# A change to a kernel

A Trainium2 kernel in raw Bass. Each change is traced through the code before it is run; then its result is given, and at the end why.

## The inputs

From the reference program:

~~~python
kernel_name = 'mk_decoder_postln_d1_seqx_r8_4dee4f'
~~~

The reference program's inputs, by name, type and shape:

~~~text
x: float32 [16, 56, 128]
ctx_768: float32 [16, 1500, 96]
L0_attn_in_proj_w: float32 [128, 288]
L0_attn_conv_w: float32 [4, 1, 288]
L0_attn_conv_b: float32 [288]
L0_attn_theta: float32 [1, 1, 32, 4, 4]
L0_attn_decay_slopes: float32 [28]
L0_attn_anchor_slopes: float32 [4]
L0_attn_score_scale: float32 [32]
L0_attn_deriv_logits: float32 [3]
L0_attn_norm_scale: float32 [32]
L0_attn_W_re: float32 [16, 4]
L0_attn_W_im: float32 [16, 4]
L0_attn_out_proj_w: float32 [128, 128]
L0_xattn_Wq: float32 [128, 128]
L0_xattn_bq: float32 [128]
L0_xattn_Wk: float32 [96, 128]
L0_xattn_bk: float32 [128]
L0_xattn_Wv: float32 [96, 128]
L0_xattn_bv: float32 [128]
L0_ffn_Wr: float32 [8, 128]
L0_ffn_br: float32 [8]
L0_ffn_W1: float32 [8, 512, 128]
L0_ffn_b1: float32 [8, 512]
L0_ffn_W2: float32 [8, 128, 512]
L0_ffn_b2: float32 [8, 128]
L0_ffn_gamma: float32 [128]
L0_ffn_beta: float32 [128]
~~~

## The kernel

This version passes the check below. Parts that the changes do not touch are left out, as marked.

~~~python
from contextlib import ExitStack
from math import log, pi, sqrt
import numpy as np
import concourse.bass as bass
from concourse import mybir
ALU = mybir.AluOpType
ACT = mybir.ActivationFunctionType
AX = mybir.AxisListType
F32 = mybir.dt.float32
F16 = mybir.dt.float16
U32 = mybir.dt.uint32
B, L, D = 16, 56, 128
K, H, M = 32, 4, 4
TAPS = 4
SK, DC = 1500, 96
E, F = 8, 512
T = B * L
HALVES = 2
HB = B // HALVES
HW = HB * L
PAIRS = B // 2
PT = 2 * L
PPH = PAIRS // HALVES
GAP = 64
GT = GAP + L
KP, KC = 125, 12
SN = 500
SB = SK // SN
FC = F // 128
HT = 128
WS = 16.0
MAGIC = 1.5 * 2.0 ** 23
LN_EPS = 1e-5
V_DOWN = 20
FIRST = [("w_in", 3 * D), ("conv_b", 3), ("theta", M), ("slope", 1), ("dist", L), ("score_scale", 1), ("deriv", 3)]
SMALL = [("norm_scale", 2 * M), ("w_ri", 2 * M * H), ("group_mask", D), ("ident", D), ("w_out", D), ("w_q", D), ("b_q", 1),
         ("w_k", DC + 1), ("w_v", D), ("w_r", E), ("b_r", E), ("gamma", D), ("beta", D), ("b_1", E * FC),
         ("b_2", D), ("iota", E)]
def places(names):
    at, n = {}, 0
    for name, width in names:
        at[name] = (n, n + width)
        n += width
    return at, n
class Own:
    def __init__(self, eng, sem):
        self.eng, self.sem, self.base, self.n = eng, sem, 0, 0
    def turn(self, base):
        self.base, self.n = base, 0
    def mark(self, ins):
        ins.then_inc(self.sem, 1)
        self.n += 1
        return self.base + self.n
    def need(self, value):
        self.eng.wait_ge(self.sem, value)
def decoder_kernel(nc, x_T, x_tok, ctx, ctx_T, first, conv_w, small, w_1, w_2, out):
    with ExitStack() as stack:
        def sb(name, shape, dt=F32):
            return stack.enter_context(nc.sbuf_tensor(name, shape, dt))
        def sem(name):
            return stack.enter_context(nc.semaphore(name))
        bank = stack.enter_context(nc.psum_tensor("bank", [128, 8, 512], F32))
# ... lines 63 to 67 left out
        def par(name, rows=128):
            a, b = at1[name] if name in at1 else at2[name]
            return (first_sb if name in at1 else small_sb)[0:rows, a:b]
# ... lines 71 to 75 left out
        reset = sb("reset", [128, M * HW])
# ... lines 77 to 84 left out
        x1 = sb("x1", [PT, PAIRS, D])
# ... lines 86 to 119 left out
        mv = sb("mv", [PT, PAIRS, 2])
        lnv = sb("lnv", [PT, PAIRS])
        rstd = sb("rstd", [PT, PAIRS])
# ... lines 123 to 131 left out
        hh = terms[:, 0:nh // 2].bitcast(F16).rearrange("p (s f j t) -> p s f j t", s=2, f=FC, j=PAIRS)
        hl = sums[:, 0:nh // 2].bitcast(F16).rearrange("p (s f j t) -> p s f j t", s=2, f=FC, j=PAIRS)
        carrier = sb("carrier", [128, 1])
        b1_now = sb("b1_now", [128, 2, FC])
        logit = sb("logit", [PT, PAIRS, E])
        top = sb("top", [PT, PAIRS, 8])
        topi = sb("topi", [PT, PAIRS, 8], U32)
        topf = sb("topf", [PT, PAIRS, 2])
        tsm = sb("tsm", [PT, 6, PAIRS])
        rw = sb("rw", [PT, PAIRS, E])
        rws = sb("rws", [PT, PAIRS, E])
        rwT = sb("rwT", [E, T])
        nmr = sb("nmr", [PT, PPH])
        acc = xtok
        s_in = sem("first_params_loaded")
        s_cw = [sem(f"conv_weights_loaded_{g}") for g in range(3)]
        s_xT = [sem(f"x_transposed_loaded_{c}") for c in range(HALVES)]
        s_par = sem("small_params_loaded")
        s_xtok = sem("x_tokens_loaded")
        s_ctx = [sem(f"ctx_loaded_{s}") for s in range(2)]
        s_ctxT = [sem(f"ctxT_loaded_{s}") for s in range(2)]
        s_w = [sem(f"expert_weights_loaded_{s}") for s in range(4)]
        s_cst = sem("constants_set")
        s_ones = sem("context_ones_set")
        s_convw = sem("conv_folded")
# ... lines 157 to 159 left out
        s_warm = sem("ones_for_warming")
# ... lines 161 to 184 left out
        own_v, own_a, own_g = sem("vector_own"), sem("scalar_own"), sem("gpsimd_own")
# ... lines 186 to 191 left out
        a_res, a_rstd, a_x2 = sem("attended_stats_ready"), sem("attend_rstd_ready"), sem("x2_ready")
        a_x2t, a_x2T, a_x2s = sem("x2_turned"), sem("x2T_ready"), sem("x2_split")
        m_wl = sem("expert_weights_split")
        m_log, m_logit, m_e = sem("logits_done"), sem("routing_dve"), sem("routing_exp")
        m_rw, m_rt, m_rwT = (sem("router_weights_ready"), sem("router_weights_turned"),
                              sem("router_weights_T_ready"))
        m_l1, m_relu, m_hl = sem("hidden_done"), sem("relu_done"), sem("hidden_split")
        m_b1, m_x2b = sem("b1_ready"), sem("x2_plus_beta_ready")
        m_l2, m_acc = sem("expert_out_done"), sem("expert_out_added")
        m_pad = sem("hidden_pads_set")
        mo_v = sem("vector_experts_own")
        f_bias = sem("final_bias_ready")
        f_var, f_rstd, f_out = sem("final_variance_ready"), sem("final_rstd_ready"), sem("final_ready")
        s_store = sem("stored")
        block = stack.enter_context(nc.Block())
        VALUE, GATE, SCORE = range(3)
        Z_ORDER = [(0, VALUE), (0, SCORE), (1, VALUE), (1, SCORE), (0, GATE), (1, GATE)]
        Z = {cg: n for n, cg in enumerate(Z_ORDER)}
        Y_BANK, SS_BANK, O_BANK, T_BANK = (6, 4), (7, 5), (3, 6), (6, 6)
        def part(e, n):
            return (n % FC, n // FC) if isinstance(e, int) and e == 0 else (n // HALVES, n % HALVES)
        C_EPS, C_HALFPI, C_FACTOR, C_ONE = range(4)
        @block.sync
        def _(sp_):
            sp_.dma_start(first_sb[:], first).then_inc(s_in, 16)
            def taps(g):
                sp_.dma_start(convw_sb[:, g].rearrange("p k n -> p (k n)"),
                              conv_w[g * TAPS * D:(g + 1) * TAPS * D].partition_broadcast(128)).then_inc(s_cw[g], 16)
            taps(VALUE)
            def tokens(c):
                sp_.dma_start(xpad[:, c * HB:(c + 1) * HB], x_T[:, c * HB:(c + 1) * HB]).then_inc(s_xT[c], 16)
            tokens(0)
            taps(SCORE)
            tokens(1)
            taps(GATE)
            sp_.dma_start(small_sb[:], small).then_inc(s_par, 16)
            sp_.dma_start(xtok[:], x_tok).then_inc(s_xtok, 16)
            def ctx_pair(i, s):
                for j in range(2):
                    sp_.dma_start(ctxT_slot[0:DC, s, j, :], ctx_T[2 * i + j]).then_inc(s_ctxT[s], 16)
            def ctx_rows(i, s):
                for j in range(2):
                    sp_.dma_start(ctx_slot[:, s, j],
                                  ctx[2 * i + j]).then_inc(s_ctx[s], 16)
            def load_w(which, e, s):
                src = (w_1, w_2)[which][e]
                sp_.dma_start(w_raw[:, s, which, :], src).then_inc(s_w[2 * which + s], 16)
            for s in range(2):
                ctx_pair(s, s)
                ctx_rows(s, s)
            for s in range(2):
                load_w(0, s, s)
                load_w(1, s, s)
            def next_ctx(i, s):
                sp_.wait_ge(a_s, i + 2)
                ctx_pair(i + 3, 1 - s)
                sp_.wait_ge(a_pv, i + 1)
                ctx_rows(i + 2, s)
            sp_.wait_ge(a_s, 1)
            ctx_pair(2, 0)
            with sp_.Fori(0, PAIRS // 2 - 2) as t:
                next_ctx(2 * t, 0)
                next_ctx(2 * t + 1, 1)
            next_ctx(PAIRS - 4, 0)
            sp_.wait_ge(a_pv, PAIRS - 2)
            ctx_rows(PAIRS - 1, 1)
            with sp_.Fori(0, E // 2 - 1) as t:
                for s in range(2):
                    for which in range(2):
                        sp_.wait_ge(m_wl, 4 * t + 2 * s + 1 + which)
                        load_w(which, 2 * t + s + 2, s)
            for half in range(HALVES):
                w = slice(half * PPH, (half + 1) * PPH)
                sp_.wait_ge(f_out, half + 1)
                sp_.dma_start(out[:, w, :], x1[:, w, :]).then_inc(s_store, 16)
            sp_.wait_ge(s_store, 16 * HALVES)
        @block.tensor
        def _(pe):
            def keep_warm(n):
                for _ in range(n):
                    mm = pe.matmul(bank[:, O_BANK[0], 0:HW // 2], reset[:, 0:D], reset[:, 0:HW // 2], start=True,
                                   stop=True)
                return mm
            pe.wait_ge(s_warm, 1)
            keep_warm(5).then_inc(s_warm, 1)
            for c, g in Z_ORDER:
                if g == VALUE:
                    pe.wait_ge(s_xT[c], 16)
                pe.wait_ge(s_convw, (VALUE, SCORE, GATE).index(g) + 1)
                for k in range(TAPS):
                    mm = pe.matmul(bank[:, Z[c, g], 0:HW], w_conv[:, g, k, :],
                                   xpad[:, HB * c:HB * (c + 1), k:k + L], start=(k == 0), stop=(k == TAPS - 1))
                mm.then_inc(s_z, 1)
            def group_sums(c, n):
                pe.wait_ge(s_blk, 1)
                pe.wait_ge(s_sum, 3 * c + 1 + n)
                if c and n == 0:
                    pe.wait_ge(s_gate, 2)
                for j in range(n * M, n * M + M):
                    mm = pe.matmul(bank[:, Y_BANK[c], 0:HW], w_blk[:, j, :], sums[:, j * HW:(j + 1) * HW],
                                   start=(j == 0), stop=(j == 2 * M - 1))
                mm.then_inc(s_y, 1)
            def group_squares(c, first, last):
                for j in range(first, last):
                    if j % M == 0:
                        pe.wait_ge(s_sq, 2 * c + 1 + j // M)
                    mm = pe.matmul(bank[:, SS_BANK[c], 0:HW], par("group_mask"), squares[:, j * HW:(j + 1) * HW],
                                   start=(j == 0), stop=(j == 2 * M - 1))
                if last == 2 * M:
                    mm.then_inc(s_ss, 1)
            def project_out(c):
                pe.wait_ge(s_yg, c + 1)
                for j in range(PPH):
                    mm = pe.matmul(bank[0:PT, O_BANK[c], j * D:(j + 1) * D], y_gated[:, c, j * PT:(j + 1) * PT],
                                   par("w_out"), start=True, stop=True)
                mm.then_inc(s_o, 1)
            def turn_x1(c):
                pe.wait_ge(s_x1, c + 1)
                for j in range(PPH):
                    mm = pe.transpose(bank[:, T_BANK[c], j * PT:(j + 1) * PT], x1[:, c * PPH + j, :],
                                      ident[0:PT, 0:PT])
                mm.then_inc(s_x1t, 1)
            group_sums(0, 0)
            group_squares(0, 0, M)
# ... lines 316 to 320 left out
            def query(i):
                pe.matmul(bank[:, 7, 0:PT], par("w_q"), x1T[:, bass.ds(i * PT, PT)],
                          start=True, stop=True).then_inc(a_q, 1)
            def query_keys(i):
                pe.wait_ge(a_qsb, i + 1)
                pe.matmul(bank[0:DC + 1, 7, 128:128 + PT], par("w_k"), q_sb[:], start=True, stop=True).then_inc(a_qk, 1)
            def scores(i, s, turn):
                pe.wait_ge(a_qksb, i + 1)
                pe.wait_ge(s_ctxT[s], turn)
                for j, rows in ((0, GAP), (1, L)):
                    for n in range(SB):
                        mm = pe.matmul(bank[j * GAP:j * GAP + rows, n, 0:SN], qk_sb[:, j * L:j * L + rows],
                                       ctxT_slot[:, s, j, n * SN:(n + 1) * SN], start=True, stop=True)
                mm.then_inc(a_s, 1)
            def turn_weights(s, third):
                for c in range(4 * third, 4 * third + 4):
                    mm = pe.transpose(bank[0:KP, 3 + third, (c % 4) * GT:(c % 4 + 1) * GT],
                                      exp_sb[s][:, c * KP:(c + 1) * KP], ident[0:GT, 0:GT])
                mm.then_inc(a_t, 1)
            def context_sum(i, s, turn):
                pe.wait_ge(a_et, 3 * i + 3)
                pe.wait_ge(s_ctx[s], turn)
                for j, rows in ((0, GAP), (1, L)):
                    for c in range(KC):
                        mm = pe.matmul(bank[j * GAP:j * GAP + rows, 6, 0:DC],
                                       expT_sb[:, c, j * GAP:j * GAP + rows], ctx_slot[:, s, j, c, :],
                                       start=(c == 0), stop=(c == KC - 1))
                mm.then_inc(a_pv, 1)
            def turn_sum(i):
                pe.wait_ge(a_u, i + 1)
                pe.transpose(bank[0:DC + 1, 7, 256:256 + GT], u_sb[:], ident[0:GT, 0:GT]).then_inc(a_ut, 1)
            def values(i):
                pe.wait_ge(a_utsb, i + 1)
                pe.matmul(bank[0:PT, 6, 128:128 + D], uT_sb[:], par("w_v", DC + 1), start=True,
                          stop=True).then_inc(a_r, 1)
            def turn_x2(i):
                pe.wait_ge(a_x2, i + 1)
                pe.transpose(bank[:, 7, 384:384 + PT], x2_now[:], ident[0:PT, 0:PT]).then_inc(a_x2t, 1)
            def attend_turn(i, s, ctxT_next, ctx_last, stage=2, more=True, last=False):
                pe.wait_ge(a_exp, i + 1)
                if not last:
# ... lines 362 to 404 left out
            attend_turn(1, 1, 64, 32, stage=1)
            with pe.Fori(1, PAIRS // 2 - 1) as t:
                attend_turn(2 * t, 0, 32 * t + 32, 32 * t)
                attend_turn(2 * t + 1, 1, 32 * t + 64, 32 * t + 32)
            attend_turn(PAIRS - 2, 0, 16 * PAIRS, 16 * PAIRS - 32, more=False)
            attend_turn(PAIRS - 1, 1, None, 16 * PAIRS, more=False, last=True)
            def hidden(e, s, n):
                f, c = part(e, n)
                for k, (w, x) in enumerate(((w1h, x2h), (w1h, x2l), (w1l, x2h))):
                    mm = pe.matmul(bank[:, n % 4, 0:HW], w[:, s, f * 128:(f + 1) * 128],
                                   x[:, c * HW:(c + 1) * HW], start=(k == 0), stop=(k == 2))
                mm.then_inc(m_l1, 1)
            def outs(e, s, n):
                half = n // 2
                if n == 0:
                    pe.wait_ge(m_wl, 2 * e + 2)
                    pe.wait_ge(m_hl, 8 * e + 8)
                if n % 2 == 0:
                    pe.wait_ge(m_acc, 2 * e + 1 + half)
                for i in (2 * n, 2 * n + 1):
                    j = i % PPH
                    for f in range(FC):
                        for k, (h_, w_) in enumerate(((hh, w2h), (hh, w2l), (hl, w2h))):
                            mm = pe.matmul(bank[:, 4 + 2 * s + half, j * D:(j + 1) * D], h_[:, s, f, i, :],
                                           w_[:, s, f, :], start=(f == 0 and k == 0), stop=(f == FC - 1 and k == 2))
                if n % 2:
                    mm.then_inc(m_l2, 1)
            def logits(i):
                return pe.matmul(bank[0:PT, 4, i * E:(i + 1) * E], x2T[:, i * PT:(i + 1) * PT], par("w_r"),
                                 start=True, stop=True)
            pe.wait_ge(m_wl, 1)
            pe.wait_ge(a_x2s, PAIRS)
            hidden(0, 0, 0)
            hidden(0, 0, 1)
            pe.wait_ge(a_vr, PAIRS - 1)
            context_sum(PAIRS - 1, 1, 16 * PAIRS)
            pe.wait_ge(a_x2T, PAIRS - 1)
            turn_x2(PAIRS - 2)
# ... lines 443 to 453 left out
            for n in range(4, 8):
                pe.wait_ge(m_relu, n - 3)
                hidden(0, 0, n)
            pe.wait_ge(m_rw, 1)
            for i in range(PAIRS):
                mm = pe.transpose(bank[0:E, 4 + i // PPH, (i % PPH) * PT:(i % PPH + 1) * PT], rw[:, i, :],
                                  ident[0:PT, 0:PT])
            mm.then_inc(m_rt, 1)
            pe.wait_ge(m_rwT, 1)
            for i in range(PAIRS):
                mm = pe.matmul(bank[0:PT, 6 + i // PPH, (i % PPH) * D:(i % PPH + 1) * D],
                               rwT[:, i * PT:(i + 1) * PT], par("b_2", E), start=True, stop=True)
            mm.then_inc(m_l2, 2)
            def expert_turn(e, s):
                pe.wait_ge(m_wl, 2 * e + 3)
                for n in range(4):
                    for k in (2 * n, 2 * n + 1):
                        pe.wait_ge(m_relu, 8 * e + k + 5)
                        hidden(e + 1, 1 - s, k)
                    outs(e, s, n)
            pe.wait_ge(m_pad, 2)
            with pe.Fori(0, E // 2 - 1) as t:
                expert_turn(2 * t, 0)
                expert_turn(2 * t + 1, 1)
            expert_turn(E - 2, 0)
            for n in range(4):
                outs(E - 1, 1, n)
        @block.scalar
        def _(act):
            own = Own(act, own_a)
            act.preload_act_table_set("natural_log_exp_and_others")
            act.wait_ge(s_sd, 1)
            nc.scalar.activation(sp[:, 1:2], sp[:, 0:1], ACT.Exp, scale=-1.0).then_inc(s_sp, 1)
            nc.scalar.activation(dsm[:, 4:7], dsm[:, 0:3], ACT.Exp).then_inc(s_sp, 1)
            act.wait_ge(s_sp, 1)
            act.wait_ge(s_cst, 1)
            nc.scalar.activation(sp[:, 2:3], sp[:, 1:2], ACT.Ln, bias=cst[:, C_ONE:C_ONE + 1]).then_inc(s_sp, 1)
            act.wait_ge(s_sd, 2)
            nc.scalar.activation(time_w[:], par("dist"), ACT.Exp, scale=sp[:, 3:4]).then_inc(s_sp, 1)
            act.wait_ge(s_in, 16)
            def read_values(c):
                act.wait_ge(s_z, Z[c, VALUE] + 1)
                nc.scalar.activation(xv[:, c, :], bank[:, Z[c, VALUE], 0:HW], ACT.Identity,
                                     bias=par("conv_b")[:, 0:1]).then_inc(s_xv, 1)
            def read_scores(c):
                act.wait_ge(s_z, Z[c, SCORE] + 1)
                act.wait_ge(s_sd, 3)
                nc.scalar.activation(sc[:, c, :], bank[:, Z[c, SCORE], 0:HW], ACT.Identity, bias=sbias[:],
                                     scale=par("score_scale")).then_inc(s_sc, 1)
            def exponentials(c):
                act.wait_ge(s_score, c + 1)
                nc.scalar.activation(sc[:, c, :], sc[:, c, :], ACT.Exp).then_inc(s_p, 1)
            def read_gates(c):
                act.wait_ge(s_z, Z[c, GATE] + 1)
                gr = own.mark(nc.scalar.activation(xg[:, c, :], bank[:, Z[c, GATE], 0:HW], ACT.Identity,
                                                   bias=par("conv_b")[:, 1:2]))
                own.need(gr)
                nc.scalar.activation(gate[:, c, :], xg[:, c, :], ACT.Tanh, scale=0.5).then_inc(s_gate, 1)
            def cosines(c):
                act.wait_ge(s_phase, c + 1)
                a = own.mark(nc.scalar.activation(pc[c], ph[c], ACT.Abs))
                own.need(a)
                nc.scalar.activation(pc[c], pc[c], ACT.Sin, scale=-1.0,
                                     bias=cst[:, C_HALFPI:C_HALFPI + 1]).then_inc(s_trig, 1)
            def sines(c):
                nc.scalar.activation(ph[c], ph[c], ACT.Sin).then_inc(s_trig, 1)
            def square(c, n):
                act.wait_ge(s_sum, 3 * c + 1 + n)
                if c:
                    act.wait_ge(s_ss, c)
                w = slice(n * M * HW, (n + 1) * M * HW)
                nc.scalar.activation(squares[:, w], sums[:, w], ACT.Square).then_inc(s_sq, 1)
            def factor(c):
                act.wait_ge(s_v, c + 1)
                a = own.mark(nc.scalar.activation(sc[:, c, :], sc[:, c, :], ACT.Ln, scale=2.0 ** -V_DOWN))
                own.need(a)
                nc.scalar.activation(sc[:, c, :], sc[:, c, :], ACT.Exp, scale=-0.5,
                                     bias=cst[:, C_FACTOR:C_FACTOR + 1]).then_inc(s_f, 1)
            def inv_std(own_, var, tmp, to, done):
                a = own_.mark(nc.scalar.activation(tmp, var, ACT.Ln, bias=cst[0:PT, C_EPS:C_EPS + 1]))
                own_.need(a)
                nc.scalar.activation(to, tmp, ACT.Exp, scale=-0.5).then_inc(done, 1)
            def mix_inv_std(c):
                w = slice(c * PPH, (c + 1) * PPH)
                act.wait_ge(s_var, c + 1)
                inv_std(own, mv[:, w, 1], lnv[:, w], rstd[:, w], s_rstd)
            def x1T_copy(c):
                act.wait_ge(s_x1t, c + 1)
                nc.scalar.copy(x1T[:, c * HW:(c + 1) * HW], bank[:, T_BANK[c], 0:HW]).then_inc(s_x1T, 1)
# ... lines 543 to 566 left out
            def queries(i):
                act.wait_ge(a_q, i + 1)
                nc.scalar.activation(q_sb[:], bank[:, 7, 0:PT], ACT.Identity, bias=qbias[:],
                                     scale=1.0 / sqrt(D)).then_inc(a_qsb, 1)
            def weights_exp(i, s):
                act.wait_ge(a_max, i + 1)
                nc.scalar.activation(exp_sb[s].rearrange("q (n k) -> q n k", n=SB), bank[0:GT, 0:SB, 0:SN], ACT.Exp,
                                     bias=neg_max[0:GT, :], accum_out=den[:, s:s + 1]).then_inc(a_exp, 1)
            def turned_sum(i):
                act.wait_ge(a_ut, i + 1)
                nc.scalar.copy(uT_sb[:].rearrange("d (j l) -> d j l", j=2),
                               bank[0:DC + 1, 7, 256:256 + 2 * GAP].rearrange("d (j l) -> d j l", j=2)[:, :, 0:L]
                               ).then_inc(a_utsb, 1)
            def attended_inv_std(i):
                act.wait_ge(a_res, i + 1)
                inv_std(loop, mv[:, 0, 1:2], lnv[:, 0:1], rstd[:, 0:1], a_rstd)
            def attend_turn(i, s, first=False, second=False, more=True, last=False):
                if second:
                    x1T_copy(1)
# ... lines 586 to 610 left out
            def relu(e, s, n):
                f, c = part(e, n)
                if n == 0:
                    act.wait_ge(m_b1, e + 1)
                act.wait_ge(m_l1, 8 * e + n + 1)
                nc.scalar.activation(hh[:, s, f, c * PPH:(c + 1) * PPH, 0:PT], bank[:, n % 4, 0:HW]
                                     .rearrange("p (j t) -> p j t", j=PPH), ACT.Relu, scale=1.0 / WS,
                                     bias=b1_now[:, s, f:f + 1])
            def relu_again(e, s, n, wait=True):
                f, c = part(e, n)
                if wait:
                    act.wait_ge(m_hl, 8 * e + n - 3)
                nc.scalar.activation(hid[:, n % 4, :], bank[:, n % 4, 0:HW], ACT.Relu, scale=1.0 / WS,
                                     bias=b1_now[:, s, f:f + 1]).then_inc(m_relu, 1)
            def b1_copy(e, s):
                a = at2["b_1"][0]
                nc.scalar.copy(b1_now[:, s, :], small_sb[:, bass.ds(a + FC * e, FC)]).then_inc(m_b1, 1)
            def first_relu(n):
                relu(0, 0, n)
                relu_again(0, 0, n, wait=n > 3)
# ... lines 631 to 639 left out
            for n in range(4, 8):
                first_relu(n)
            def expert_turn(e, s):
                b1_copy(e, s)
                for n in range(2 * FC):
                    if n == 0:
                        act.wait_ge(m_l2, 2 * e)
                    relu(e, s, n)
                    relu_again(e, s, n)
            with act.Fori(0, E // 2 - 1) as t:
                expert_turn(2 * t + 1, 1)
                expert_turn(2 * t + 2, 0)
            expert_turn(E - 1, 1)
            for k, (n, half) in enumerate(((0, 0), (1, 0), (0, 1), (1, 1))):
                w = slice(half * PPH, (half + 1) * PPH)
                act.wait_ge(f_var, k + 1)
                inv_std(own, mv[:, w, 1], lnv[:, w], rstd[:, w], f_rstd)
                if (n, half) == (0, 1):
                    act.wait_ge(f_bias, 1)
                    for j in range(PPH):
                        ins = nc.scalar.activation(x1[:, j, :], acc[:, j, :], ACT.Identity, bias=nmr[:, j:j + 1],
                                                   scale=rstd[:, j:j + 1])
                    ins.then_inc(f_out, 1)
        @block.vector
        def _(dve):
            own = Own(dve, own_v)
            V = nc.vector
            V.memset(reset[:, 0:HW], 1.0).then_inc(s_warm, 1)
            own.mark(V.memset(reset[:, HW:], 1.0))
            V.memset(u_sb[:, DC:], 1.0)
            V.memset(cst[:, C_EPS:C_EPS + 1], LN_EPS)
            V.memset(cst[:, C_HALFPI:C_HALFPI + 1], pi / 2)
            V.memset(cst[:, C_FACTOR:C_FACTOR + 1], -0.5 * V_DOWN * log(2.0) - log(2.0))
            V.memset(cst[:, C_ONE:C_ONE + 1], 1.0).then_inc(s_cst, 1)
            own.need(1)
            dve.wait_ge(s_warm, 2)
            own.mark(V.memset(reset[:].rearrange("p (n l) -> p n l", l=L)[:, :, 0:1], 0.0))
            def fold(g):
                dve.wait_ge(s_cw[g], 16)
                V.tensor_tensor(w_conv[:, g], par("w_in")[:, g * D:(g + 1) * D].unsqueeze(1)
                                .broadcast_to([128, TAPS, D]), convw_sb[:, g], ALU.mult).then_inc(s_convw, 1)
            dve.wait_ge(s_in, 16)
            fold(VALUE)
            own.mark(V.scalar_tensor_tensor(sp[:, 0:1], par("slope"), -1.0, par("slope"), ALU.mult, ALU.max))
            a = own.mark(V.tensor_reduce(dsm[:, 3:4], par("deriv"), AX.X, ALU.max))
            own.need(a)
            V.tensor_scalar(dsm[:, 0:3], par("deriv"), dsm[:, 3:4], None, ALU.subtract).then_inc(s_sd, 1)
            own.mark(V.tensor_scalar(theta_t[:], par("theta"), 1.0 / (2 * pi), None, ALU.mult))
            dve.wait_ge(s_sp, 3)
            a = own.mark(V.scalar_tensor_tensor(sp[:, 3:4], par("slope"), 0.0, sp[:, 2:3], ALU.max, ALU.add))
            own.need(a)
            V.tensor_scalar(sp[:, 3:4], sp[:, 3:4], -1.0, None, ALU.mult).then_inc(s_sd, 1)
            V.tensor_tensor(sbias[:], par("conv_b")[:, 2:3], par("score_scale"), ALU.mult).then_inc(s_sd, 1)
            a = own.mark(V.tensor_reduce(dsm[:, 7:8], dsm[:, 4:7], AX.X, ALU.add))
            own.need(a)
            a = own.mark(V.reciprocal(dsm[:, 7:8], dsm[:, 7:8]))
            own.need(a)
            a = own.mark(V.tensor_scalar(dsm[:, 8:11], dsm[:, 4:7], dsm[:, 7:8], None, ALU.mult))
            own.need(a)
            a = own.mark(V.tensor_scalar(dsm[:, 11:12], dsm[:, 10:11], -1.0, None, ALU.mult))
            fold(SCORE)
            fold(GATE)
            dve.wait_ge(s_par, 16)
            V.tensor_scalar(qbias[:], par("b_q"), 1.0 / sqrt(D), None, ALU.mult).then_inc(s_sd, 1)
            a = own.mark(V.tensor_tensor(w_rin[:], par("w_ri").rearrange("p (j h) -> p j h", j=2 * M),
                                         par("norm_scale").unsqueeze(2).broadcast_to([128, 2 * M, H]), ALU.mult))
            own.need(a)
            for j in range(2 * M):
                ins = V.tensor_tensor(w_blk[:, j, :].rearrange("p (k h) -> p k h", k=K),
                                      w_rin[:, j, :].unsqueeze(1).broadcast_to([128, K, H]),
                                      par("group_mask").rearrange("p (k h) -> p k h", k=K), ALU.mult)
            ins.then_inc(s_blk, 1)
            W = M * HW
            def clip(c):
                dve.wait_ge(s_sc, c + 1)
                V.tensor_scalar(sc[:, c, :], sc[:, c, :], 20.0, -20.0, ALU.min, ALU.max).then_inc(s_score, 1)
            def gates(c):
                dve.wait_ge(s_gate, c + 1)
                own.mark(V.scalar_tensor_tensor(gate[:, c, :], gate[:, c, :], 1.0, xg[:, c, :], ALU.add, ALU.mult))
            def weights(c):
# ... lines 720 to 729 left out
                own.need(b)
                V.scalar_tensor_tensor(q0, q0, dsm[:, 8:9], pw, ALU.add, ALU.mult).then_inc(s_poly, 1)
            def turns(c):
                dve.wait_ge(s_xv, c + 1)
# ... lines 734 to 738 left out
                own.need(a)
            def phases(c, between=None):
                for m in range(M):
                    a = own.mark(V.scalar_tensor_tensor(ph[c][:, m, :], xv[:, c, :], par("theta")[:, m:m + 1],
# ... lines 743 to 747 left out
            def cos_terms(c):
                dve.wait_ge(s_trig, 2 * c + 1)
                dve.wait_ge(s_poly, c + 1)
                a = own.mark(V.tensor_tensor(terms[:, 0:W].rearrange("p (m w) -> p m w", m=M), pc[c],
                                             poly[c].unsqueeze(1).broadcast_to([128, M, HW]), ALU.mult))
                return a
            def scan_re(c, terms_ready):
                own.need(terms_ready)
                if c:
                    dve.wait_ge(s_y, 2 * c - 1)
                    dve.wait_ge(s_sq, 2 * c - 1)
                V.tensor_tensor_scan(sums[:, 0:W], reset[:], terms[:, 0:W], 0.0, ALU.mult, ALU.add).then_inc(s_sum, 1)
                return own.mark(V.tensor_tensor_scan(sums[:, 2 * W:2 * W + HW], reset[:, 0:HW],
                                                     terms[:, 2 * W:2 * W + HW], 0.0, ALU.mult, ALU.add))
            def scan_im(c, weights_summed):
# ... lines 763 to 766 left out
                V.tensor_tensor_scan(sums[:, W:2 * W], reset[:], terms[:, W:2 * W], 0.0, ALU.mult,
                                     ALU.add).then_inc(s_sum, 2)
                own.need(weights_summed)
                a = own.mark(V.tensor_scalar(sc[:, c, :], sums[:, 2 * W:2 * W + HW], 1e-4, sqrt(LN_EPS),
                                             ALU.max, ALU.mult))
                own.need(a)
                return own.mark(V.tensor_tensor(sc[:, c, :], sc[:, c, :], sc[:, c, :], ALU.mult))
            def split(which, e, s, turn, own_):
                raw = w_raw[:, s, which, :]
                high, low = ((w1h[:, s, :], w1l[:, s, :]),
                             (w2h[:, s].rearrange("p f d -> p (f d)"), w2l[:, s].rearrange("p f d -> p (f d)")))[which]
                dve.wait_ge(s_w[2 * which + s], turn)
                a = own_.mark(V.tensor_scalar(high, raw, WS, None, ALU.mult))
                own_.need(a)
                V.scalar_tensor_tensor(low, raw, WS, high, ALU.mult, ALU.subtract).then_inc(m_wl, 1)
            def variance(c):
                dve.wait_ge(s_ss, c + 1)
                own.need(dens[c])
                V.scalar_tensor_tensor(sc[:, c, :], bank[:, SS_BANK[c], 0:HW], 1.0 / (2 * H * M), sc[:, c, :],
                                       ALU.mult, ALU.add).then_inc(s_v, 1)
            def gated(c):
                dve.wait_ge(s_f, c + 1)
                a = own.mark(V.tensor_tensor(gate[:, c, :], gate[:, c, :], sc[:, c, :], ALU.mult))
                own.need(a)
                V.tensor_tensor(y_gated[:, c, :], bank[:, Y_BANK[c], 0:HW], gate[:, c, :], ALU.mult).then_inc(s_yg, 1)
# ... lines 792 to 803 left out
            def mixed_norm(c):
                dve.wait_ge(s_rstd, c + 1)
                for j in range(c * PPH, (c + 1) * PPH):
                    ins = V.tensor_scalar(x1[:, j, :], x1[:, j, :], mv[:, j, 0:1], rstd[:, j:j + 1],
                                          ALU.subtract, ALU.mult)
                ins.then_inc(s_x1, 1)
# ... lines 810 to 832 left out
            def query_keys(i):
                dve.wait_ge(a_qk, i + 1)
                V.tensor_copy(qk_sb[:], bank[0:DC + 1, 7, 128:128 + PT]).then_inc(a_qksb, 1)
            def maximum(i):
                dve.wait_ge(a_s, i + 1)
                V.tensor_reduce(neg_max[0:GT, :], bank[0:GT, 0:SB, 0:SN], AX.XY, ALU.max,
                                negate=True).then_inc(a_max, 1)
            def x2T_copy(i):
                dve.wait_ge(a_x2t, i + 1)
                V.tensor_copy(x2T[:, bass.ds(i * PT, PT)], bank[:, 7, 384:384 + PT]).then_inc(a_x2T, 1)
            def inverse(i, s):
                dve.wait_ge(a_exp, i + 1)
                V.reciprocal(rden[:, s:s + 1], den[:, s:s + 1]).then_inc(a_rden, 1)
            def sum_copy(i, s):
                dve.wait_ge(a_rden, i + 1)
                dve.wait_ge(a_pv, i + 1)
                V.tensor_scalar(u_sb[:, 0:DC], bank[0:GT, 6, 0:DC], rden[:, s:s + 1], None, ALU.mult).then_inc(a_u, 1)
            def turned_copy(i):
                for n in (1, 2):
                    dve.wait_ge(a_t, 3 * i + n + 1)
                    V.tensor_copy(expT_sb[:, 4 * n:4 * n + 4, :], bank[0:KP, 3 + n, 0:4 * GT]
                                  .rearrange("p (c q) -> p c q", c=4)).then_inc(a_et, 1)
# ... lines 855 to 900 left out
            def hidden_low(e, s, n):
                f, c = part(e, n)
                dve.wait_ge(m_relu, 8 * e + n + 1)
                w = slice(c * PPH, (c + 1) * PPH)
                V.tensor_tensor(hl[:, s, f, w, 0:PT], hid[:, n % 4, :].rearrange("p (j t) -> p j t", j=PPH),
                                hh[:, s, f, w, 0:PT], ALU.subtract).then_inc(m_hl, 1)
            def add_outs(e, s, half):
                dve.wait_ge(m_l2, 2 * e + half + 3)
                dve.wait_ge(m_acc, 2 * e + half + 3)
                for j in range(PPH):
                    i = half * PPH + j
                    ins = V.scalar_tensor_tensor(acc[:, i, :], bank[0:PT, 4 + 2 * s + half, j * D:(j + 1) * D],
                                                 rws[:, i, bass.ds(e, 1)], acc[:, i, :], ALU.mult, ALU.add)
                ins.then_inc(m_acc, 1)
            hidden_low(0, 0, 0)
            hidden_low(0, 0, 1)
# ... lines 917 to 942 left out
            def spread(x):
                return x.unsqueeze(2).broadcast_to([PT, PAIRS, E])
# ... lines 945 to 951 left out
            own.need(a)
            V.tensor_scalar(rws[:], rw[:], 1.0 / WS, None, ALU.mult).then_inc(m_rw, 1)
            hidden_low(0, 0, 4)
            hidden_low(0, 0, 5)
# ... lines 956 to 958 left out
            hidden_low(0, 0, 7)
            dve.wait_ge(m_l2, 2)
            for half in range(HALVES):
                w = slice(half * PPH, (half + 1) * PPH)
                ins = V.tensor_tensor(acc[:, w, :], bank[0:PT, 6 + half, :].rearrange("p (j d) -> p j d", j=PPH),
                                      x2[:, w, :], ALU.add)
            ins.then_inc(m_acc, 4)
            def expert_turn(e, s, w1_turn, w2_turn):
                hidden_low(e + 1, 1 - s, 0)
                dve.wait_ge(m_l2, 2 * e + 2)
                split(1, e + 1, 1 - s, w2_turn, weight_own)
                hidden_low(e + 1, 1 - s, 1)
                hidden_low(e + 1, 1 - s, 2)
                if w1_turn is not None:
                    dve.wait_ge(m_l1, 8 * e + 8)
                    split(0, e + 2, s, w1_turn, weight_own)
                hidden_low(e + 1, 1 - s, 3)
                hidden_low(e + 1, 1 - s, 4)
                hidden_low(e + 1, 1 - s, 5)
                add_outs(e, s, 0)
                hidden_low(e + 1, 1 - s, 6)
                hidden_low(e + 1, 1 - s, 7)
                add_outs(e, s, 1)
            with dve.Fori(0, E // 2 - 1) as t:
                weight_own.turn(4 * t)
                expert_turn(2 * t, 0, 16 * t + 32, 16 * t + 16)
                expert_turn(2 * t + 1, 1, 16 * t + 32, 16 * t + 32)
            weight_own.turn(4 * (E // 2 - 1))
            expert_turn(E - 2, 0, None, 16 * (E // 2))
            def stats(half):
                for j in range(half * PPH, (half + 1) * PPH):
                    a = own.mark(V.bn_stats(stat[:, j, :], acc[:, j, :]))
                own.need(a)
                for j in range(half * PPH, (half + 1) * PPH):
                    a = V.bn_aggr(mv[:, j, :], stat[:, j, :])
                a.then_inc(f_var, 1)
            for half in range(HALVES):
                add_outs(E - 1, 1, half)
                dve.wait_ge(m_acc, 2 * E + 3 + half)
                if half:
                    dve.wait_ge(f_rstd, 2)
                    V.scalar_tensor_tensor(nmr[:], mv[:, 0:PPH, 0], -1.0, rstd[:, 0:PPH], ALU.mult,
                                           ALU.mult).then_inc(f_bias, 1)
                stats(half)
                dve.wait_ge(f_var, 2 * half + 1)
                for j in range(half * PPH, (half + 1) * PPH):
                    a = own.mark(V.scalar_tensor_tensor(acc[:, j, :], acc[:, j, :], mv[:, j, 0:1], par("gamma", PT),
                                                        ALU.subtract, ALU.mult))
                own.need(a)
                dve.wait_ge(m_x2b, 1)
                dve.wait_ge(f_rstd, 2 * half + 1)
                for j in range(half * PPH, (half + 1) * PPH):
                    a = own.mark(V.scalar_tensor_tensor(acc[:, j, :], acc[:, j, :], rstd[:, j:j + 1], x2b[:, j, :],
                                                        ALU.mult, ALU.add))
                own.need(a)
                stats(half)
            dve.wait_ge(f_rstd, 4)
            for j in range(PPH, PAIRS):
                ins = V.tensor_scalar(x1[:, j, :], acc[:, j, :], mv[:, j, 0:1], rstd[:, j:j + 1],
                                      ALU.subtract, ALU.mult)
            ins.then_inc(f_out, 1)
        @block.gpsimd
        def _(pool):
            own = Own(pool, own_g)
            G = nc.gpsimd
            G.memset(ctxT_slot[DC:DC + 1], 1.0).then_inc(s_ones, 1)
            pool.wait_ge(s_ones, 1)
            pool.wait_ge(s_cst, 1)
            pool.wait_ge(s_xv, 2)
            pool.wait_ge(s_sd, 2)
            for m in range(M):
                a = own.mark(G.tensor_scalar(ph[1][:, m, :], xv[:, 1, :], theta_t[:, m:m + 1], MAGIC,
                                             ALU.mult, ALU.add))
            own.need(a)
            G.tensor_scalar(ph[1], ph[1], -MAGIC, 2 * pi, ALU.add, ALU.mult).then_inc(s_turns, 1)
            for c in range(HALVES):
                pool.wait_ge(s_trig, 2 * c + 2)
                pool.wait_ge(s_poly, c + 1)
                if c:
                    pool.wait_ge(s_sum, 3 * c)
                W = M * HW
                ins = G.tensor_tensor(terms[:, W:2 * W].rearrange("p (m w) -> p m w", m=M), ph[c],
                                      poly[c].unsqueeze(1).broadcast_to([128, M, HW]), ALU.mult)
                ins.then_inc(s_im, 1)
            loop = Own(pool, loop_g)
            def keep(i):
                pool.wait_ge(a_x2, i + 1)
                G.tensor_copy(x2[:, bass.ds(i, 1), :].rearrange("p i d -> p (i d)"), x2_now[:]).then_inc(a_x2s, 1)
                pool.wait_ge(a_x2T, i + 2)
                xs = bass.ds(i * PT, PT)
                a = loop.mark(G.tensor_copy(x2h[:, xs], x2T[:, xs]))
                loop.need(a)
                G.tensor_tensor(x2l[:, xs], x2T[:, xs], x2h[:, xs], ALU.subtract).then_inc(a_x2s, 1)
            with pool.Fori(0, PAIRS) as i:
                loop.turn(i)
                keep(i)
            pool.wait_ge(a_x2s, 2 * PAIRS)
            G.tensor_tensor(x2b, x2, par("beta", PT).unsqueeze(1).broadcast_to([PT, PAIRS, D]),
                            ALU.add).then_inc(m_x2b, 1)
            for x in (hh, hl):
                G.memset(x.rearrange("p s f j t -> p (s f j) t")[:, :, PT:HT], 0.0).then_inc(m_pad, 1)
    return nc
def kernel(x, ctx_768, L0_attn_in_proj_w, L0_attn_conv_w, L0_attn_conv_b, L0_attn_theta, L0_attn_decay_slopes,
# ... lines 1062 to 1067 left out
    def f32(a):
        return np.asarray(a)
    def rows(a):
        return np.broadcast_to(f32(a).reshape(1, -1), (128, f32(a).size))
    def pad(a):
        a = f32(a)
        return np.concatenate([a, np.zeros((128 - a.shape[0], a.shape[1]), a.dtype)])
# ... lines 1075 to 1082 left out
    small = {
# ... lines 1084 to 1090 left out
        "norm_scale": np.tile(ns, (K, 1)),
        "w_ri": np.tile(w_ri.reshape(H, 2 * M * H), (K, 1)),
# ... lines 1093 to 1121 left out
    args = [nc.dram_tensor(name, a.shape, mybir.dt.from_np(a.dtype), kind="ExternalInput").ap()
            for name, a in arrays.items()]
    out = nc.dram_tensor("out", (PT, PAIRS, D), F32, kind="ExternalOutput").ap()
# ... lines 1125 to 1128 left out
~~~

## The check

Each version is built for the chip and then run in the instruction-level simulator with its race detector on. The run must end, and the outputs must be finite and agree with the reference within bounds. A version can fail by a data race, a semaphore race, a deadlock, NaN or inf, wrong values, a read of memory that it has not written, or a refusal by the build. The simulator fills memory that was never written with NaN and refuses most reads of bytes that still belong to an earlier tile.

## Change 1, to the kernel above

~~~diff
--- before.py
+++ after.py
@@ -141,7 +141,8 @@
         rw = sb("rw", [PT, PAIRS, E])
         rws = sb("rws", [PT, PAIRS, E])
         rwT = sb("rwT", [E, T])
-        nmr = sb("nmr", [PT, PPH])
+        nmr = sb("nmr", [PT, PAIRS])
+        rstd2 = sb("rstd2", [PT, PAIRS])
         acc = xtok
         s_in = sem("first_params_loaded")
         s_cw = [sem(f"conv_weights_loaded_{g}") for g in range(3)]
@@ -201,6 +202,8 @@
         m_pad = sem("hidden_pads_set")
         mo_v = sem("vector_experts_own")
         f_bias = sem("final_bias_ready")
+        f_last = sem("final_last_ready")
+        m_last = sem("last_expert_out_done")
         f_var, f_rstd, f_out = sem("final_variance_ready"), sem("final_rstd_ready"), sem("final_ready")
         s_store = sem("stored")
         block = stack.enter_context(nc.Block())
@@ -209,7 +212,8 @@
         Z = {cg: n for n, cg in enumerate(Z_ORDER)}
         Y_BANK, SS_BANK, O_BANK, T_BANK = (6, 4), (7, 5), (3, 6), (6, 6)
         def part(e, n):
-            return (n % FC, n // FC) if isinstance(e, int) and e == 0 else (n // HALVES, n % HALVES)
+            return (n % FC, n // FC) if isinstance(e, int) and e in (0, E - 1) else (n // HALVES, n % HALVES)
+        LAST_BANK = (6, 7, 0, 1)
         C_EPS, C_HALFPI, C_FACTOR, C_ONE = range(4)
         @block.sync
         def _(sp_):
@@ -260,11 +264,10 @@
                     for which in range(2):
                         sp_.wait_ge(m_wl, 4 * t + 2 * s + 1 + which)
                         load_w(which, 2 * t + s + 2, s)
-            for half in range(HALVES):
-                w = slice(half * PPH, (half + 1) * PPH)
-                sp_.wait_ge(f_out, half + 1)
-                sp_.dma_start(out[:, w, :], x1[:, w, :]).then_inc(s_store, 16)
-            sp_.wait_ge(s_store, 16 * HALVES)
+            for a, b, ready, count in ((0, 4, f_out, 2), (4, 6, f_out, 3), (6, 8, f_last, 1)):
+                sp_.wait_ge(ready, count)
+                sp_.dma_start(out[:, a:b, :], x1[:, a:b, :]).then_inc(s_store, 16)
+            sp_.wait_ge(s_store, 16 * 3)
         @block.tensor
         def _(pe):
             def keep_warm(n):
@@ -273,7 +276,7 @@
                                    stop=True)
                 return mm
             pe.wait_ge(s_warm, 1)
-            keep_warm(5).then_inc(s_warm, 1)
+            keep_warm(4).then_inc(s_warm, 1)
             for c, g in Z_ORDER:
                 if g == VALUE:
                     pe.wait_ge(s_xT[c], 16)
@@ -414,20 +417,27 @@
                     mm = pe.matmul(bank[:, n % 4, 0:HW], w[:, s, f * 128:(f + 1) * 128],
                                    x[:, c * HW:(c + 1) * HW], start=(k == 0), stop=(k == 2))
                 mm.then_inc(m_l1, 1)
-            def outs(e, s, n):
+            def outs(e, s, n, last=False):
                 half = n // 2
                 if n == 0:
                     pe.wait_ge(m_wl, 2 * e + 2)
+                if last and n % 2 == 0:
+                    pe.wait_ge(m_hl, 8 * e + 4 + 4 * half)
+                elif n == 0:
                     pe.wait_ge(m_hl, 8 * e + 8)
-                if n % 2 == 0:
+                if last and n < 2:
+                    pe.wait_ge(m_acc, 2 * e + 1 + n)
+                elif not last and n % 2 == 0:
                     pe.wait_ge(m_acc, 2 * e + 1 + half)
                 for i in (2 * n, 2 * n + 1):
-                    j = i % PPH
+                    to, j = (LAST_BANK[n], i % 2) if last else (4 + 2 * s + half, i % PPH)
                     for f in range(FC):
                         for k, (h_, w_) in enumerate(((hh, w2h), (hh, w2l), (hl, w2h))):
-                            mm = pe.matmul(bank[:, 4 + 2 * s + half, j * D:(j + 1) * D], h_[:, s, f, i, :],
+                            mm = pe.matmul(bank[:, to, j * D:(j + 1) * D], h_[:, s, f, i, :],
                                            w_[:, s, f, :], start=(f == 0 and k == 0), stop=(f == FC - 1 and k == 2))
-                if n % 2:
+                if last:
+                    mm.then_inc(m_last, 1)
+                elif n % 2:
                     mm.then_inc(m_l2, 1)
             def logits(i):
                 return pe.matmul(bank[0:PT, 4, i * E:(i + 1) * E], x2T[:, i * PT:(i + 1) * PT], par("w_r"),
@@ -464,20 +474,32 @@
                 mm = pe.matmul(bank[0:PT, 6 + i // PPH, (i % PPH) * D:(i % PPH + 1) * D],
                                rwT[:, i * PT:(i + 1) * PT], par("b_2", E), start=True, stop=True)
             mm.then_inc(m_l2, 2)
+            def two_hidden(e, s, n):
+                for k in (2 * n, 2 * n + 1):
+                    pe.wait_ge(m_relu, 8 * e + k - 3)
+                    hidden(e, s, k)
             def expert_turn(e, s):
                 pe.wait_ge(m_wl, 2 * e + 3)
                 for n in range(4):
-                    for k in (2 * n, 2 * n + 1):
-                        pe.wait_ge(m_relu, 8 * e + k + 5)
-                        hidden(e + 1, 1 - s, k)
+                    two_hidden(e + 1, 1 - s, n)
                     outs(e, s, n)
             pe.wait_ge(m_pad, 2)
             with pe.Fori(0, E // 2 - 1) as t:
                 expert_turn(2 * t, 0)
                 expert_turn(2 * t + 1, 1)
-            expert_turn(E - 2, 0)
-            for n in range(4):
-                outs(E - 1, 1, n)
+            pe.wait_ge(m_wl, 2 * E - 1)
+            two_hidden(E - 1, 1, 0)
+            outs(E - 2, 0, 0)
+            two_hidden(E - 1, 1, 1)
+            outs(E - 2, 0, 1)
+            two_hidden(E - 1, 1, 2)
+            outs(E - 1, 1, 0, last=True)
+            two_hidden(E - 1, 1, 3)
+            outs(E - 1, 1, 1, last=True)
+            outs(E - 2, 0, 2)
+            outs(E - 2, 0, 3)
+            outs(E - 1, 1, 2, last=True)
+            outs(E - 1, 1, 3, last=True)
         @block.scalar
         def _(act):
             own = Own(act, own_a)
@@ -650,16 +672,21 @@
                 expert_turn(2 * t + 1, 1)
                 expert_turn(2 * t + 2, 0)
             expert_turn(E - 1, 1)
-            for k, (n, half) in enumerate(((0, 0), (1, 0), (0, 1), (1, 1))):
-                w = slice(half * PPH, (half + 1) * PPH)
-                act.wait_ge(f_var, k + 1)
-                inv_std(own, mv[:, w, 1], lnv[:, w], rstd[:, w], f_rstd)
-                if (n, half) == (0, 1):
-                    act.wait_ge(f_bias, 1)
-                    for j in range(PPH):
-                        ins = nc.scalar.activation(x1[:, j, :], acc[:, j, :], ACT.Identity, bias=nmr[:, j:j + 1],
-                                                   scale=rstd[:, j:j + 1])
-                    ins.then_inc(f_out, 1)
+            def final_inv_std(q, second):
+                w = slice(2 * q, 2 * q + 2)
+                act.wait_ge(f_var, 2 * q + 1 + second)
+                inv_std(own, mv[:, w, 1], lnv[:, w], rstd2[:, w] if second else rstd[:, w], f_rstd)
+            def final_norm(q):
+                act.wait_ge(f_bias, q + 1)
+                for j in (2 * q, 2 * q + 1):
+                    ins = nc.scalar.activation(x1[:, j, :], acc[:, j, :], ACT.Identity, bias=nmr[:, j:j + 1],
+                                               scale=rstd2[:, j:j + 1])
+                ins.then_inc(f_out, 1)
+            for q in range(4):
+                final_inv_std(q, False)
+                if q:
+                    final_norm(q - 1)
+                final_inv_std(q, True)
         @block.vector
         def _(dve):
             own = Own(dve, own_v)
@@ -671,9 +698,6 @@
             V.memset(cst[:, C_HALFPI:C_HALFPI + 1], pi / 2)
             V.memset(cst[:, C_FACTOR:C_FACTOR + 1], -0.5 * V_DOWN * log(2.0) - log(2.0))
             V.memset(cst[:, C_ONE:C_ONE + 1], 1.0).then_inc(s_cst, 1)
-            own.need(1)
-            dve.wait_ge(s_warm, 2)
-            own.mark(V.memset(reset[:].rearrange("p (n l) -> p n l", l=L)[:, :, 0:1], 0.0))
             def fold(g):
                 dve.wait_ge(s_cw[g], 16)
                 V.tensor_tensor(w_conv[:, g], par("w_in")[:, g * D:(g + 1) * D].unsqueeze(1)
@@ -699,6 +723,9 @@
             a = own.mark(V.tensor_scalar(dsm[:, 11:12], dsm[:, 10:11], -1.0, None, ALU.mult))
             fold(SCORE)
             fold(GATE)
+            own.need(1)
+            dve.wait_ge(s_warm, 2)
+            own.mark(V.memset(reset[:].rearrange("p (n l) -> p n l", l=L)[:, :, 0:1], 0.0))
             dve.wait_ge(s_par, 16)
             V.tensor_scalar(qbias[:], par("b_q"), 1.0 / sqrt(D), None, ALU.mult).then_inc(s_sd, 1)
             a = own.mark(V.tensor_tensor(w_rin[:], par("w_ri").rearrange("p (j h) -> p j h", j=2 * M),
@@ -983,40 +1010,68 @@
                 weight_own.turn(4 * t)
                 expert_turn(2 * t, 0, 16 * t + 32, 16 * t + 16)
                 expert_turn(2 * t + 1, 1, 16 * t + 32, 16 * t + 32)
-            weight_own.turn(4 * (E // 2 - 1))
-            expert_turn(E - 2, 0, None, 16 * (E // 2))
-            def stats(half):
-                for j in range(half * PPH, (half + 1) * PPH):
+            def stats(q):
+                for j in (2 * q, 2 * q + 1):
                     a = own.mark(V.bn_stats(stat[:, j, :], acc[:, j, :]))
                 own.need(a)
-                for j in range(half * PPH, (half + 1) * PPH):
+                for j in (2 * q, 2 * q + 1):
                     a = V.bn_aggr(mv[:, j, :], stat[:, j, :])
                 a.then_inc(f_var, 1)
-            for half in range(HALVES):
-                add_outs(E - 1, 1, half)
-                dve.wait_ge(m_acc, 2 * E + 3 + half)
-                if half:
-                    dve.wait_ge(f_rstd, 2)
-                    V.scalar_tensor_tensor(nmr[:], mv[:, 0:PPH, 0], -1.0, rstd[:, 0:PPH], ALU.mult,
-                                           ALU.mult).then_inc(f_bias, 1)
-                stats(half)
-                dve.wait_ge(f_var, 2 * half + 1)
-                for j in range(half * PPH, (half + 1) * PPH):
+            def last_outs(q):
+                dve.wait_ge(m_last, q + 1)
+                dve.wait_ge(m_acc, 2 * E + 1 + q // 2)
+                for j in (2 * q, 2 * q + 1):
+                    a = own.mark(V.scalar_tensor_tensor(acc[:, j, :], bank[0:PT, LAST_BANK[q], (j % 2) * D:
+                                                                           (j % 2 + 1) * D],
+                                                        rws[:, j, E - 1:E], acc[:, j, :], ALU.mult, ALU.add))
+                own.need(a)
+                stats(q)
+                dve.wait_ge(f_var, 2 * q + 1)
+                for j in (2 * q, 2 * q + 1):
                     a = own.mark(V.scalar_tensor_tensor(acc[:, j, :], acc[:, j, :], mv[:, j, 0:1], par("gamma", PT),
                                                         ALU.subtract, ALU.mult))
-                own.need(a)
+                return a
+            def last_sum(q, normed):
+                own.need(normed)
                 dve.wait_ge(m_x2b, 1)
-                dve.wait_ge(f_rstd, 2 * half + 1)
-                for j in range(half * PPH, (half + 1) * PPH):
+                dve.wait_ge(f_rstd, 2 * q + 1)
+                for j in (2 * q, 2 * q + 1):
                     a = own.mark(V.scalar_tensor_tensor(acc[:, j, :], acc[:, j, :], rstd[:, j:j + 1], x2b[:, j, :],
                                                         ALU.mult, ALU.add))
                 own.need(a)
-                stats(half)
-            dve.wait_ge(f_rstd, 4)
-            for j in range(PPH, PAIRS):
-                ins = V.tensor_scalar(x1[:, j, :], acc[:, j, :], mv[:, j, 0:1], rstd[:, j:j + 1],
+                stats(q)
+            def final_bias(q):
+                w = slice(2 * q, 2 * q + 2)
+                dve.wait_ge(f_rstd, 2 * q + 2)
+                V.scalar_tensor_tensor(nmr[:, w], mv[:, w, 0], -1.0, rstd2[:, w], ALU.mult, ALU.mult).then_inc(f_bias, 1)
+            weight_own.turn(4 * (E // 2 - 1))
+            hidden_low(E - 1, 1, 0)
+            dve.wait_ge(m_l2, 2 * (E - 2) + 2)
+            split(1, E - 1, 1, 16 * (E // 2), weight_own)
+            for n in range(1, 4):
+                hidden_low(E - 1, 1, n)
+            add_outs(E - 2, 0, 0)
+            hidden_low(E - 1, 1, 4)
+            hidden_low(E - 1, 1, 5)
+            a = last_outs(0)
+            hidden_low(E - 1, 1, 6)
+            hidden_low(E - 1, 1, 7)
+            last_sum(0, a)
+            a = last_outs(1)
+            final_bias(0)
+            last_sum(1, a)
+            add_outs(E - 2, 0, 1)
+            a = last_outs(2)
+            final_bias(1)
+            last_sum(2, a)
+            a = last_outs(3)
+            final_bias(2)
+            last_sum(3, a)
+            dve.wait_ge(f_rstd, 8)
+            for j in (PAIRS - 2, PAIRS - 1):
+                ins = V.tensor_scalar(x1[:, j, :], acc[:, j, :], mv[:, j, 0:1], rstd2[:, j:j + 1],
                                       ALU.subtract, ALU.mult)
-            ins.then_inc(f_out, 1)
+            ins.then_inc(f_last, 1)
         @block.gpsimd
         def _(pool):
             own = Own(pool, own_g)
~~~

### Trace

1. Diff in order.
   - `nmr` widens to [PT, PAIRS]; `rstd2` is new.
   - Semaphores `f_last` and `m_last` are new.
   - `part` uses (n % FC, n // FC) for e = 7 as well; `LAST_BANK = (6, 7, 0, 1)`.
   - Sync issues three stores gated by `f_out` 2, `f_out` 3, `f_last` 1.
   - `keep_warm(5)` becomes 4.
   - `outs` gains `last`: other banks, `m_hl` and `m_acc` waits, increments of `m_last`.
   - PE tail is reordered around `two_hidden`.
   - Scalar tail works in quarters (`final_inv_std`, `final_norm`).
   - The zeroing memset of `reset` moves behind `fold(GATE)`.
   - Vector tail is rewritten (`last_outs`, `last_sum`, `final_bias`).

2. Sizes and names. `nmr` grows 16 bytes per partition and `rstd2` adds 32; growth is small. `nmr[:, w]` is written by `final_bias(q)` for q = 0..2 and read by `final_norm(q)` behind `f_bias`. `rstd2[:, w]` is written by the Exp in `final_inv_std(q, True)`. Columns 6 and 7 of `nmr` are neither written nor read. All new vector operands are SBUF, or one PSUM tensor plus SBUF.

3. Does every user of `part` agree for e = 7? PE calls `two_hidden(E - 1, 1, n)`, scalar `expert_turn(E - 1, 1)`, vector `hidden_low(E - 1, 1, n)`; all pass the integer 7. The loops reach at most expert 6 and pass loop expressions. So n = 0..3 means f = 0..3 with c = 0 on all three engines, and n = 4..7 is c = 1. They agree.

4. Do the early output matmuls have their hidden rows? `outs(E - 1, 1, 0, last=True)` reads pairs 0, 1 for every f; it waits `m_hl` 8*7+4 = 60, which is `hidden_low(7, 1, 3)`, covering all f for c = 0. For n = 2 the wait is 56+4+4 = 64, all of expert 7. n = 1 and n = 3 follow on the PE, needing pairs 2, 3 and 6, 7. The low part's wait also carries `m_relu`, hence `hh`. Covered.

5. PSUM banks. The initial add leaves `m_acc` at 4; after `add_outs(e, half)` it is 2e+half+5. Bank 6 was last read by `add_outs(5, 1, 0)`, value 15; n = 0 waits 2*7+1 = 15. Bank 7 by `add_outs(5, 1, 1)`, value 16; n = 1 waits 16. Banks 0 and 1 are hidden banks, filled last at k = 4 and 5, with no `m_acc` wait at n = 2. Can scalar still be reading them? `m_hl` 64 requires `hidden_low(7, 1, 7)`, which waits `m_relu` 64, so both relus on k = 4..7 are over; the Trainium skill says ScalarE's queue is strict FIFO. Closed. Vector reads bank 6 after `m_last` 1, bank 7 after 2, bank 0 after 3, bank 1 after 4; each quarter has its own bank, so PE is never writing the one being read. Expert 6 uses banks 4 and 5: bank 5 is filled by n = 2, 3 after `m_acc` 14, and `add_outs(6, 0, 1)` waits `m_l2` 16.

6. Accumulation flags. In one bank the j = 0 group finishes before j = 1 starts. The skill's PSUM page says a first matmul clears bits, not data, so column block 0 survives.

7. Counts of `m_l2`. It starts at 2; expert 5 ends at 14, `outs(6, 0, 1)` makes 15, `outs(6, 0, 3)` makes 16. Waits: scalar's reuse of `hh` slot 1 at 2*7 = 14; vector's `split(1, E - 1, ...)` at 2*6+2 = 14; `add_outs(6, 0, 0)` at 15. The last expert uses `m_last` only. `weight_own.turn(12)` precedes the split as before, and `m_wl` reaches 16 there. All met.

8. Is there a cycle in the tail? PE: hidden 0,1; outs6 0; hidden 2,3; outs6 1; hidden 4,5 (`m_relu` 57, 58); outs7 0 (`m_hl` 60, `m_wl` 16); hidden 6,7 (`m_relu` 59, 60); outs7 1; outs6 2, 3; outs7 2 (`m_hl` 64). Scalar's `relu_again` at n = 7 needs `m_hl` 60, supplied by vector's first four low parts. Vector: low 0, split, low 1..3, `add_outs(6, 0, 0)` needing 15, low 4,5, `last_outs(0)` needing `m_last` 1, low 6,7. Low 4,5 need hidden 4,5 only; low 6,7 need hidden 6,7, not vector's later work. No cycle there.

9. Final exchange, run by hand. `last_outs(0)` gives `f_var` 1; scalar gives `f_rstd` 1; `last_sum(0)` waits 1, gives `f_var` 2; scalar gives `f_rstd` 2. `last_outs(1)` gives `f_var` 3; `final_bias(0)` waits `f_rstd` 2, gives `f_bias` 1; scalar gives `f_rstd` 3 from `f_var` 3, then `final_norm(0)`. `last_sum(1)` waits 3, gives 4. Quarter 2: `f_var` 5, `f_rstd` 4 for `final_bias(1)`, then 5 and 6. Last: `f_var` 7, `final_bias(2)` on `f_rstd` 6, `last_sum(3)` on 7, `f_var` 8, `f_rstd` 8, final vector op. Scalar's wait 2q+1+second matches each. `m_acc` waits 17 and 18 equal the totals after `add_outs(6, 0, 0)` and `add_outs(6, 0, 1)`. No stall.

10. Overwrites in the exchange. Second `bn_aggr` on `mv[:, j]` could race scalar's first Ln; `last_sum` waits `f_rstd` 2q+1 first. `lnv` is rewritten only after `f_var` 2q+2, itself behind that `f_rstd`. `stat` is rewritten after the `f_var` wait. `final_norm(q)` reads scalar's own `rstd2`: `f_bias` q+1 follows vector's wait on `f_rstd` 2q+2, so the Exp has completed. `acc[:, j]` is final by then, since `own.need(a)` stands before `stats(q)`, and `add_outs(6, 0, 1)` touches pairs 4..7 only. Same-engine vector reads after writes, which the skill warns are not safe by queue order, are each behind `own.need` or a semaphore.

11. Stores. `final_norm(0)`, `(1)`, `(2)` bring `f_out` to 1, 2, 3: pairs 0..3 ready at 2, pairs 4, 5 at 3; vector's pairs 6, 7 at `f_last` 1. The total 48 matches three DMAs.

12. The moved memset. It keeps `own.need(1)` and `s_warm` 2, so the ones memset and PE's warm reads are over. PE needs only `s_warm` 1 before, so no cycle with `fold`. Own marks are numbered in code order, so later values shift together. `scan_re` waits `terms_ready`, a later mark of the same engine. Parts of `scan_im`, `phases` and `turns` are left out, but no printed line needs the zeros earlier.

13. Weighing. No fault was found. The riskiest new access is the PE write to banks 0 and 1 from `outs(E - 1, 1, 2, last=True)` on, closed by `pe.wait_ge(m_hl, 8 * e + 4 + 4 * half)` = 64. Left-out aliases leave some doubt. The forecast is a pass.

Verdict before the run: it passes the check (chance of passing: 88 in 100).

### Result

The version passed the check.

## Why change 1 passed

A near version failed with a data race:

~~~text
PsumBankConflict: PSUM bank conflict (core 0): DVE READ(bank) and the earlier PE WRITE(bank) both use PSUM bank 6, partitions 0-31, and nothing orders them: the earlier instruction is PE instruction #1334 and engine DVE is only synchronized with PE instructions through #1313.
Prior Instruction I-1217 :  PE Matmult out=[dt.float32@bank_set+3456:[[4096, 128], [1, 128]]] in=[dt.float16@w2h_set+512:[[1024, 128], [1, 128]], dt.float16@sums_set+4480:[[8192, 128], [1, 128]]] start_tensor_calc=False stop_tensor_calc=False tile_size=(128, 128) tile_position=(0, 0) 
[cut]
~~~

From that version to this one:

~~~diff
--- before.py
+++ after.py
@@ -214,4 +214,5 @@
         def part(e, n):
             return (n % FC, n // FC) if isinstance(e, int) and e in (0, E - 1) else (n // HALVES, n % HALVES)
+        LAST_BANK = (6, 7, 0, 1)
         C_EPS, C_HALFPI, C_FACTOR, C_ONE = range(4)
         @block.sync
@@ -425,11 +426,13 @@
                 elif n == 0:
                     pe.wait_ge(m_hl, 8 * e + 8)
-                if n % 2 == 0:
+                if last and n < 2:
+                    pe.wait_ge(m_acc, 2 * e + 1 + n)
+                elif not last and n % 2 == 0:
                     pe.wait_ge(m_acc, 2 * e + 1 + half)
                 for i in (2 * n, 2 * n + 1):
-                    j = i % PPH
+                    to, j = (LAST_BANK[n], i % 2) if last else (4 + 2 * s + half, i % PPH)
                     for f in range(FC):
                         for k, (h_, w_) in enumerate(((hh, w2h), (hh, w2l), (hl, w2h))):
-                            mm = pe.matmul(bank[:, 4 + 2 * s + half, j * D:(j + 1) * D], h_[:, s, f, i, :],
+                            mm = pe.matmul(bank[:, to, j * D:(j + 1) * D], h_[:, s, f, i, :],
                                            w_[:, s, f, :], start=(f == 0 and k == 0), stop=(f == FC - 1 and k == 2))
                 if last:
@@ -1019,6 +1022,6 @@
                 dve.wait_ge(m_acc, 2 * E + 1 + q // 2)
                 for j in (2 * q, 2 * q + 1):
-                    a = own.mark(V.scalar_tensor_tensor(acc[:, j, :], bank[0:PT, 6 + q // 2, (j % PPH) * D:
-                                                                           (j % PPH + 1) * D],
+                    a = own.mark(V.scalar_tensor_tensor(acc[:, j, :], bank[0:PT, LAST_BANK[q], (j % 2) * D:
+                                                                           (j % 2 + 1) * D],
                                                         rws[:, j, E - 1:E], acc[:, j, :], ALU.mult, ALU.add))
                 own.need(a)
~~~

The easiest place to break is the last expert's output, which vector now drains in quarters while PE goes on. Of PE's progress on the last expert `last_outs(q)` waits only for `m_last` q+1 (its other wait, `m_acc`, counts vector's own adds), so after quarter 0 PE may already be in `outs(E - 1, 1, 1, last=True)`. `LAST_BANK = (6, 7, 0, 1)` keeps this right: PE writes quarter 1 to bank 7 while vector reads bank 6.

The near version had `4 + 2 * s + half` and read `6 + q // 2`, so quarters 0 and 1 shared bank 6. Its message names a PE write at `bank_set+3456`; 3456 = 6*512 + 384, that is bank 6, column block 3, pair 3, hence n = 1. PE was known only through #1313. #1334 is 21 later, which fits six matmuls of `two_hidden(E - 1, 1, 3)` plus fifteen into n = 1. The DVE instruction itself is cut; likely it is `last_outs(0)`.

The deciding rule is in the message and the Trainium skill's PSUM page alike: two engines may not touch one bank and quadrant unordered, even at disjoint columns.

Reuse of the other banks is closed too: `m_acc` 15 and 16 for banks 6 and 7, `m_hl` 64 for banks 0 and 1. A chip was not run.

The trace in hindsight. The forecast was right. Step 5 decided it: "each quarter has its own bank", with `m_acc` 15 and 16 and `m_hl` 64 covering reuse; those counts recompute correctly.

Step 8 has one false phrase: "Low 4,5 need hidden 4,5 only". They wait `m_relu` 61 and 62, so they also need scalar's `relu_again`, which itself waits `m_hl` 57 and 58; those come from earlier low parts, so no cycle arises.

Step 12's "later values shift together" is inexact: the marks between the old and the new place of the memset drop by one, and those after it keep their numbers. Each printed wait uses the value that `mark` returned, or the constant 1 for a mark that did not move, so no wait breaks. Step 12 also rested partly on the left-out lines of `scan_im`, `phases` and `turns`. The pass settles for the simulator that the later zeroing of `reset` and the left-out aliases do no harm.

To carry over. When a consumer is released after part of a PSUM bank instead of the whole, check which bank the producer writes next: a disjoint column range in the same bank and quadrant is still a conflict.
